# A change to a kernel

A Trainium2 kernel in Tile for eight cores. Each change is traced through the code before it is run; then its result is given, and at the end why.

## The inputs

From the reference program:

~~~python
kernel_name = 'mk_flamingo_gated_d1_seqx_r4_0ad9af'
~~~

The reference program's inputs, by name, type and shape, before any split over the cores:

~~~text
x: bfloat16 [64, 128, 256]
ctx_1024: bfloat16 [64, 128, 256]
g_xattn: bfloat16 [1]
g_ffn: bfloat16 [1]
L0_xattn_Wq: bfloat16 [256, 256]
L0_xattn_bq: bfloat16 [256]
L0_xattn_Wk: bfloat16 [256, 256]
L0_xattn_bk: bfloat16 [256]
L0_xattn_Wv: bfloat16 [256, 256]
L0_xattn_bv: bfloat16 [256]
L0_xattn_Wo: bfloat16 [256, 256]
L0_xattn_bo: bfloat16 [256]
L0_ffn_router_w1: bfloat16 [256, 128]
L0_ffn_router_w2: bfloat16 [128, 16]
L0_ffn_w1: bfloat16 [16, 256, 512]
L0_ffn_w2: bfloat16 [16, 256, 512]
L0_ffn_w3: bfloat16 [16, 512, 256]
~~~

## The kernel

This version passes the check below. Parts that the changes do not touch are left out, as marked.

~~~python
import numpy as np
import concourse.bass as bass
from concourse import mybir
from concourse.libnrt import PhysicalAddress, get_dma_mask_from_physical, logical_to_physical_core_id
BF = mybir.dt.bfloat16
FP16 = mybir.dt.float16
F32 = mybir.dt.float32
ACTF = mybir.ActivationFunctionType
OP = mybir.AluOpType
ET = mybir.EngineType
NB = 8
HB = 4
NE = 16
G = 2
GT = G * 128
CAP = 64
SAFE = 1e20
DEBUG = True
NEG = -3.0e38
def input_shard_spec():
    ax = ("core_a", "core_b", "hbm")
    return {"x": (ax, None, None), "ctx_1024": (ax, None, None)}
def _consts():
# ... lines 24 to 28 left out
    ang = t[None, :] * inv[i % 8][:, None]
    tab = np.where((rr < 16)[:, None], np.cos(ang), np.sin(ang))
    same = (r[:, None] // 32) == (r[None, :] // 32)
    m = same & ((r[:, None] % 16) == (r[None, :] % 16))
    e = np.eye(128, dtype=np.float32)
    f = np.concatenate([tab, tab * 0.25, m], axis=1).astype(np.float32)
    h = np.concatenate([np.broadcast_to(np.arange(128), (128, 128)), np.broadcast_to(np.arange(1, 65), (128, 64)), r[:, None]], axis=1).astype(np.float32)
    return e, f, h
LAT = {"PE": 210, "ACT": 190, "DVE": 130, "POOL": 110}
class Plan:
    def __init__(self, banks=8):
        self.steps, self.index, self.banks = [], {}, banks
    def add(self, name, eng, dur, fn, deps=(), acq=0, rel=(), tail=0, tab=None, grp=None, late=False):
        assert name not in self.index, name
        self.index[name] = len(self.steps)
        self.steps.append(dict(name=name, eng=eng, dur=dur, fn=fn, deps=tuple(deps), acq=acq, rel=tuple(rel), tail=tail, tab=tab, grp=grp, late=late))
    def order(self):
        n = len(self.steps)
# ... lines 47 to 53 left out
        def level(i):
            stack = [i]
            while stack:
                k = stack[-1]
                todo = [c for c in succ[k] if bl[c] is None]
                if todo:
                    stack.extend(todo)
                    continue
                stack.pop()
                st = steps[k]
                bl[k] = st["dur"] + max([st["tail"]] + [bl[c] + LAT[st["eng"]] for c in succ[k]])
        for i in range(n):
            level(i)
        holders, group = {}, {}
        for i, st in enumerate(steps):
            for r in st["rel"]:
                holders.setdefault(self.index[r], set()).add(i)
            if st["grp"] is not None:
                group.setdefault(st["grp"], set()).add(i)
        done, start, engt = [None] * n, [None] * n, {}
        free, releases, t = self.banks, [], 0.0
# ... lines 75 to 77 left out
        for i in range(n):
            if not left[i]:
                ready.setdefault(steps[i]["eng"], set()).add(i)
        count, tab, lock = 0, "any", set()
        while count < n:
            free += sum(c for x, c in releases if x <= t)
            releases = [x for x in releases if x[0] > t]
            hit = False
            for eng in ("PE", "ACT", "DVE", "POOL"):
                if engt.get(eng, 0.0) > t:
                    continue
                best = None
                for i in ready.get(eng, ()):
                    st = steps[i]
                    if rt[i] > t or free < st["acq"]:
                        continue
                    cost = 0
                    if eng == "ACT" and st["tab"]:
                        if lock and i not in lock and st["tab"] == "silu":
                            continue
                        if st["tab"] != "tanh" and tab not in ("any", st["tab"]):
                            cost = 1300
                    if best is None or bl[i] - cost > best[0]:
# ... lines 101 to 107 left out
                ready[eng].discard(i)
                free -= st["acq"]
                start[i], done[i] = t, t + cost + st["dur"]
                engt[eng] = done[i]
                if eng == "ACT" and st["tab"] in ("exp", "silu"):
                    tab = st["tab"]
                    if st["grp"] is not None:
                        lock = lock or set(group[st["grp"]])
                        lock.discard(i)
                for k in set(succ[i]):
                    left[k] -= 1
                    lat = LAT[eng] if (steps[k]["eng"] != eng or eng == "DVE") else 0
                    rt[k] = max(rt[k], done[i] + lat)
                    if not left[k]:
                        ready.setdefault(steps[k]["eng"], set()).add(k)
                for r in st["rel"]:
                    h = self.index[r]
                    if all(done[k] is not None for k in holders[h]):
                        releases.append((max(done[k] for k in holders[h]) + 150, steps[h]["acq"]))
            if not hit:
                nxt = [x for x in engt.values() if x > t] + [x for x, _ in releases]
# ... lines 129 to 132 left out
    def emit(self, switch=None):
        if DEBUG:
            idx, st, dn = self.order()
            print("PLAN", max(dn))
            for i in idx:
                print("PL %7.0f %7.0f %-4s %s" % (st[i], dn[i], self.steps[i]["eng"], self.steps[i]["name"]))
        for i in self.order()[0]:
            if self.steps[i]["late"] and switch:
                switch()
                switch = None
            self.steps[i]["fn"]()
def kernel(tc, ins, outs):
# ... lines 145 to 155 left out
    ):
# ... lines 157 to 162 left out
        BUFS = {"S": 3, "pj": 2, "ov": 2, "tk": 1}
        def ps(tag, dt=F32):
            n = 512 if dt == F32 else 1024
            if pp[1] is None:
                return pp[0].tile([128, n], dt, name="psb", tag="psb", bufs=8)
            return pp[1].tile([128, n], dt, name="ps" + tag, tag=tag, bufs=BUFS[tag])
        x_sb = iop.tile([128, NB, 256], BF, name="x_sb")
        c_sb = ap.tile([128, NB, 256], BF, name="c_sb", bufs=1)
        xd, cd = ins["x"], ins["ctx_1024"]
        ect = ap.tile([128, 128], F32, name="ect", bufs=1)
        fct = ap.tile([128, 384], F32, name="fct", bufs=1)
        hct = ap.tile([128, 193], F32, name="hct", bufs=1)
        wn = {nm: ap.tile([128, 2, 256], BF, name=f"wn_{nm}", bufs=1) for nm in "qkvo"}
        rows = ap.tile([1, 4, 256], BF, name="rows", bufs=1)
        gr = cp.tile([1, 2], BF, name="gr")
        def ldx(q, dst, src, b):
            q.dma_start(out=dst[:, b:b + G], in_=src[b:b + G].rearrange("b t d -> t b d"))
        def ldw(q, nm):
            q.dma_start(out=wn[nm][:], in_=ins[f"L0_xattn_W{nm}"][:, :].rearrange("(c p) d -> p c d", p=128))
        def ldr(q, j):
            q.dma_start(out=rows[:, j], in_=ins["L0_xattn_" + ("bq", "bk", "bv", "bo")[j]][:].unsqueeze(0))
# ... lines 184 to 191 left out
        ones_r = cp.tile([1, 128], BF, name="ones_r")
        nc.vector.memset(ones_r[:], 1.0)
        ones_c = cp.tile([128, 1], BF, name="ones_c")
        nc.vector.memset(ones_c[:], 1.0)
        flag = cp.tile([1, 1], mybir.dt.int32, name="flag")
        nhalf = cp.tile([128, 2], F32, name="nhalf")
        nc.vector.memset(nhalf[:], -0.5)
        wz = cp.tile([128, 256], BF, name="wz")
        nc.vector.memset(wz[:], 0.0)
        wps = ps("S")
        def keep_warm(n=1):
            for _ in range(n):
                nc.tensor.matmul(wps[:, 0:256], lhsT=wz[:, 0:128], rhs=wz[:], start=True, stop=True)
        keep_warm(12)
        warm = cp.tile([1, 1], F32, name="warm")
# ... lines 207 to 218 left out
        rw1 = cp.tile([128, 2, 128], BF, name="rw1")
        nc.sync.dma_start(out=rw1[:], in_=ins["L0_ffn_router_w1"][:, :].rearrange("(c p) d -> p c d", p=128))
        rw2 = cp.tile([128, 16], BF, name="rw2")
        nc.sync.dma_start(out=rw2[:], in_=ins["L0_ffn_router_w2"][:, :])
        w1s, w2s, w3s = [], [], []
        for e in range(NE):
            a = wp.tile([128, 2, 512], BF, name=f"w1_{e}")
            b = wp.tile([128, 2, 512], BF, name=f"w2_{e}")
            c = wp.tile([128, 4, 256], BF, name=f"w3_{e}")
# ... lines 228 to 233 left out
        pidx_t = cp.tile([128, 1], F32, name="pidx")
        pidx = pidx_t[:]
        ident = cp.tile([128, 128], BF, name="ident")
        identh = cp.tile([128, 128], FP16, name="identh")
        mt = cp.tile([128, 128], BF, name="mt")
        itok = cp.tile([128, 128], BF, name="itok")
        iotc = cp.tile([128, 64], BF, name="iotc")
        nc.vector.tensor_copy(ident[:], ect[:])
        def lnstats(srcs):
            n = len(srcs)
            mv = wk.tile([128, 2, 2], F32, name="bmv", tag="bmv", bufs=6)
            rs = wk.tile([128, 2], F32, name="brs", tag="brs", bufs=6)
            ve = wk.tile([128, 2], F32, name="bve", tag="bve", bufs=6)
            for j, src in enumerate(srcs):
                st = wk.tile([128, 6], F32, name="bst", tag="bst", bufs=8)
                nc.vector.bn_stats(st[:], src)
                nc.vector.bn_aggr(mv[:, j], st[:])
            nc.gpsimd.tensor_scalar(ve[:, 0:n], mv[:, 0:n, 1], 1e-5, None, OP.add)
            nc.gpsimd.tensor_tensor(rs[:, 0:n], ve[:, 0:n], nhalf[:, 0:n], OP.pow)
            return mv, rs
        xn = ap.tile([128, NB, 256], FP16, name="xn", bufs=1)
        def xln(grp):
            mv, rs = lnstats([x_sb[:, G * grp + j] for j in range(G)])
            for j in range(G):
                b = G * grp + j
                nc.vector.tensor_scalar(xn[:, b], x_sb[:, b], mv[:, j, 0:1], rs[:, j:j + 1], OP.subtract, OP.mult)
        def add_xln(pl, g):
            T = {}
            def st():
                T["mv"] = wk.tile([128, 2, 2], F32, name="bmv", tag="bmv", bufs=6)
                sts = []
                for j in range(G):
                    q = wk.tile([128, 6], F32, name="bst", tag="bst", bufs=8)
                    nc.vector.bn_stats(q[:], x_sb[:, G * g + j])
                    sts.append(q)
                for j in range(G):
                    nc.vector.bn_aggr(T["mv"][:, j], sts[j][:])
            def pw():
                T["rs"] = wk.tile([128, 2], F32, name="brs", tag="brs", bufs=6)
                ve = wk.tile([128, 2], F32, name="bve", tag="bve", bufs=6)
                nc.gpsimd.tensor_scalar(ve[:], T["mv"][:, :, 1], 1e-5, None, OP.add)
                nc.gpsimd.tensor_tensor(T["rs"][:], ve[:], nhalf[:], OP.pow)
            def nm():
                for j in range(G):
                    b = G * g + j
                    nc.vector.tensor_scalar(xn[:, b], x_sb[:, b], T["mv"][:, j, 0:1], T["rs"][:, j:j + 1], OP.subtract, OP.mult)
# ... lines 280 to 284 left out
        def wtrans(nm):
            t = ps("S", BF)
            v = t[:, 0:512].rearrange("p (c e) -> p c e", c=2)
            for e2 in range(2):
                for dc in range(2):
                    nc.tensor.transpose(v[:, dc, e2 * 128:(e2 + 1) * 128], wn[nm][:, e2, dc * 128:(dc + 1) * 128], ident[:])
            return v
        waug = {}
        for nm in ("k", "q"):
            v = wtrans(nm).rearrange("p c (h i) -> p (c h) i", i=16)
            wa = cp.tile([128, 2, 512], BF, name=f"waug_{nm}")
# ... lines 296 to 301 left out
        raug = ap.tile([1, 2, 512], BF, name="raug", bufs=1)
# ... lines 303 to 312 left out
        bcol = cp.tile([128, 12], F32, name="bcol")
        nc.vector.tensor_copy(bcol[:, 0:8], bps[:, 0:8])
        wvT = cp.tile([128, 2, 256], BF, name="wvT")
        nc.scalar.copy(wvT[:], wtrans("v"))
        woT = cp.tile([128, 2, 256], BF, name="woT")
# ... lines 318 to 323 left out
        tg = cp.tile([128, 2], F32, name="tg")
        nc.scalar.activation(tg[:], bcol[:, 10:12], ACTF.Tanh)
        nc.scalar.mul(woT[:], wo_ps, tg[:, 0:1])
        bvc = cp.tile([128, 2], BF, name="bvc")
        nc.vector.tensor_copy(bvc[:], bcol[:, 8:10])
        tgbo = cp.tile([1, 256], BF, name="tgbo")
        def add_consts(pl):
            T = {}
            def bo():
                T["b"] = ps("ov")
                for c in range(2):
                    nc.tensor.matmul(T["b"][0:1, 0:256], lhsT=bvc[:, c:c + 1], rhs=woT[:, c], start=(c == 0), stop=(c == 1))
            def be():
                nc.vector.scalar_tensor_tensor(tgbo[:], rows[:, 3], tg[0:1, 0:1], T["b"][0:1, 0:256], OP.mult, OP.add)
            pl.add("LA", "PE", 280, bo, ["k00"], acq=1)
            pl.add("LB", "DVE", 390, be, ["LA"], rel=["LA"])
            pl.add("LC", "POOL", 1400, later_consts, ["XP3"])
        ones64 = cp.tile([32, 128], F32, name="ones64")
        v_all = md.tile([128, NB, 16, 17], BF, name="v_all")
        qab_all = md.tile([128, 4, 4, G, 128], BF, name="qab_all")
        kr_all = md.tile([128, 4, 4, G, 128], BF, name="kr_all")
        L_all = md.tile([32, 4, 128], F32, name="L_all")
        m8_all = md.tile([32, 4, 8, 8], F32, name="m8_all")
        sm_all = md.tile([32, 4, 8], F32, name="sm_all")
        ex_all = md.tile([32, 4, 128], F32, name="ex_all")
        rw2p = cp.tile([128, G, 32], BF, name="rw2p")
# ... lines 350 to 352 left out
        def later_consts():
            nc.gpsimd.tensor_copy(pidx, hct[:, 192:193])
            nc.gpsimd.tensor_copy(itok[:], hct[:, 0:128])
            nc.gpsimd.tensor_copy(iotc[:], hct[:, 128:192])
            for b in range(G):
                nc.gpsimd.tensor_copy(rw2p[:, b, 16 * b:16 * b + 16], rw2[:])
        x1 = iop.tile([128, NB, 256], F32, name="x1")
        h16 = iop.tile([128, NB, 256], FP16, name="h16")
        zr = iop.tile([128, NB, 16], F32, name="zr")
        B = {}
        def add_proj(pl, g):
            b0 = g * G
            T = {}
            def tr(dt, key, src, idm):
                def f():
                    t = ps("pj", dt)
                    v = t[:, 0:512].rearrange("p (c j t) -> p c j t", c=2, j=G)
                    for j in range(G):
                        for c in range(2):
                            nc.tensor.transpose(v[:, c, j], src[:, b0 + j, c * 128:(c + 1) * 128], idm[:])
                    T[key] = v
                return f
            def ev(key, dt):
                def f():
                    d = ap.tile([128, 2, G, 128], dt, name=key, tag=key)
                    nc.vector.tensor_copy(d[:], T[key])
                    B[key, g] = d
                return f
            prev = g - 2
            pl.add(f"Tc{g}", "PE", 270, tr(BF, "cT", c_sb, ident), acq=1)
            pl.add(f"Tce{g}", "DVE", 331, ev("cT", BF), [f"Tc{g}"] + ([f"V{prev}"] if prev >= 0 else []), rel=[f"Tc{g}"])
            pl.add(f"Tx{g}", "PE", 270, tr(FP16, "xnT", xn, identh), [f"XN{g}"] if g else [], acq=1)
            pl.add(f"Txe{g}", "DVE", 331, ev("xnT", FP16), [f"Tx{g}"] + ([f"q{m}{prev}" for m in range(4)] if prev >= 0 else []), rel=[f"Tx{g}"])
            def bufs():
                if ("kab", g) not in B:
                    B["qab", g] = qab_all[:, g]
                    B["kab", g] = ap.tile([128, 4, G, 128], BF, name="kab", tag="kab", bufs=1)
                    B["kr", g] = kr_all[:, g]
            def mm(nm, key, m):
                def f():
                    t = ps("pj")
                    for c in range(2):
                        nc.tensor.matmul(t[:, 0:GT], lhsT=waug[nm][:, c, m * 128:(m + 1) * 128], rhs=B[key, g][:, c].rearrange("p b t -> p (b t)"), start=(c == 0), stop=(c == 1))
                    T[nm, m] = t
                return f
            def rope(nm, m):
                def f():
                    bufs()
                    tab, bc = (tabk, 4) if nm == "k" else (tabq, 0)
                    nc.vector.scalar_tensor_tensor(B[nm + "ab", g][:, m], T[nm, m][:, 0:GT].rearrange("p (b t) -> p b t", b=G), bcol[:, bc + m:bc + m + 1], tab.unsqueeze(1).broadcast_to([128, G, 128]), OP.add, OP.mult)
                return f
            def ropea(m):
                def f():
                    kb = ap.tile([128, G, 128], F32, name="kb", tag="kb", bufs=2)
                    nc.scalar.activation(kb[:].rearrange("p b t -> p (b t)"), T["k", m][:, 0:GT], ACTF.Identity, bias=bcol[:, 4 + m:5 + m])
                    T["kb", m] = kb
                return f
            def ropep(m):
                def f():
                    bufs()
                    nc.gpsimd.tensor_tensor(B["kab", g][:, m], T["kb", m][:], tabk.unsqueeze(1).broadcast_to([128, G, 128]), OP.mult)
                return f
            pq = [f"R{h}{g - 1}" for h in range(2)] if g else []
            for m in range(4):
                pl.add(f"k{m}{g}", "PE", 262, mm("k", "cT", m), [f"Tce{g}"], acq=1)
                if g > 0:
                    pl.add(f"ka{m}{g}", "ACT", 360, ropea(m), [f"k{m}{g}"] + ([f"ka{(m - 1) % 4}{g - (m == 0)}"] if (g, m) > (1, 0) else []) + ([f"ke{(m - 2) % 4}{g - (m < 2)}"] if (g, m) > (1, 1) else []), rel=[f"k{m}{g}"])
                    pl.add(f"ke{m}{g}", "POOL", 690, ropep(m), [f"ka{m}{g}"] + pq)
                else:
                    pl.add(f"ke{m}{g}", "DVE", 400, rope("k", m), [f"k{m}{g}"] + pq, rel=[f"k{m}{g}"])
                pl.add(f"q{m}{g}", "PE", 262, mm("q", "xnT", m), [f"Txe{g}"], acq=1)
                pl.add(f"qe{m}{g}", "DVE", 400, rope("q", m), [f"q{m}{g}"], rel=[f"q{m}{g}"])
            def krm(h):
                def f():
                    t = ps("pj")
                    nc.tensor.matmul(t[:], lhsT=mt[:], rhs=B["kab", g][:, 2 * h:2 * h + 2].rearrange("p m b t -> p (m b t)"), start=True, stop=True)
                    T["kr", h] = t
                return f
            def kre(h):
                def f():
                    nc.scalar.copy(B["kr", g][:, 2 * h:2 * h + 2].rearrange("p m b t -> p (m b t)"), T["kr", h][:])
                return f
            for h in range(2):
                pl.add(f"R{h}{g}", "PE", 262, krm(h), [f"ke{2 * h}{g}", f"ke{2 * h + 1}{g}"], acq=1)
                pl.add(f"Re{h}{g}", "ACT", 478, kre(h), [f"R{h}{g}"], rel=[f"R{h}{g}"])
            def vm():
                t = ps("pj")
                for j in range(G):
                    for c in range(2):
                        nc.tensor.matmul(t[:, j * 256:(j + 1) * 256], lhsT=B["cT", g][:, c, j], rhs=wvT[:, c], start=(c == 0), stop=(c == 1))
                T["v"] = t
            def ve():
                nc.scalar.copy(v_all[:, b0:b0 + 2, :, 0:16], T["v"][:].rearrange("p (b h i) -> p b h i", b=G, i=16))
            pl.add(f"V{g}", "PE", 524, vm, [f"Tce{g}"], acq=1)
            pl.add(f"Ve{g}", "ACT", 478, ve, [f"V{g}"], rel=[f"V{g}"])
        def add_scores(pl, b):
            g, j = divmod(b, G)
            T = {}
            def s_mm(h):
                def f():
                    B.setdefault(("pt", b), [None] * 4)
                    qab, kr = qab_all[:, g], kr_all[:, g]
                    for k in (2 * h, 2 * h + 1):
                        T[k] = ps("S")
                    for m in range(4):
                        for k in (2 * h, 2 * h + 1):
                            nc.tensor.matmul(T[k][:, m * 128:(m + 1) * 128], lhsT=kr[32 * k:32 * k + 32, m, j], rhs=qab[32 * k:32 * k + 32, m, j], start=True, stop=True)
                return f
            def ex(k):
                def f():
                    B["pt", b][k] = md.tile([128, 4, 128], BF, name="pt", tag="pt", bufs=6)
                    nc.scalar.activation(B["pt", b][k][:].rearrange("p m t -> p (m t)"), T[k][:], ACTF.Exp)
                return f
            def av(k):
                def f():
                    if k == 0:
                        T["a"] = ps("tk")
                    for m in range(4):
                        hh = 4 * m + k
                        nc.tensor.matmul(T["a"][:, hh * 17:hh * 17 + 17], lhsT=B["pt", b][k][:, m], rhs=v_all[:, b, hh], start=True, stop=True)
                return f
            def rc():
                T["v"] = T["a"][:, 0:272].rearrange("p (h i) -> p h i", i=17)
                nc.vector.reciprocal(zr[:, b].unsqueeze(2), T["v"][:, :, 16:17])
            def on():
                if j == 0:
                    B["o", g] = wk.tile([128, G, 256], BF, name="o", tag="o", bufs=3)
                nc.vector.tensor_tensor(B["o", g][:, j].rearrange("p (h i) -> p h i", i=16), T["v"][:, :, 0:16], zr[:, b].unsqueeze(2).broadcast_to([128, 16, 16]), OP.mult)
            src = [f"Re{h}{g}" for h in range(2)] + [f"qe{m}{g}" for m in range(4)]
            for h in range(2):
                n = 2 * b + h
                pl.add(f"S{b}{h}", "PE", 400, s_mm(h), src + ([f"S{(n - 1) // 2}{(n - 1) % 2}"] if n else []) + ([f"E{(n - 2) // 2}{2 * (n % 2) + kk}" for kk in range(2)] if n > 1 else []), acq=2)
                for k in (2 * h, 2 * h + 1):
                    pl.add(f"E{b}{k}", "ACT", 478, ex(k), [f"S{b}{h}"] + ([f"AV{(4 * b + k - 6) // 4}{(4 * b + k - 6) % 4}"] if 4 * b + k >= 6 else []) + ([f"E{(4 * b + k - 1) // 4}{(k - 1) % 4}"] if b + k else []), rel=[f"S{b}{h}"], tab="exp", grp=g, tail=8000 if b < 4 else 0)
            for k in range(4):
                pl.add(f"AV{b}{k}", "PE", 110, av(k), [f"E{b}{k}", f"Ve{g}"] + ([f"AV{b}0"] if k else [f"E{b}{kk}" for kk in range(3)]), acq=1 if k == 0 else 0)
            pl.add(f"Z{b}", "DVE", 165, rc, [f"AV{b}{k}" for k in range(4)])
            pl.add(f"N{b}", "DVE", 335, on, [f"Z{b}"] + ([f"N{b - 1}"] if j else []), rel=[f"AV{b}0"])
        TO = {}
        def add_out(pl, g, part, direct=False):
            b0 = g * G
            T = TO.setdefault(g, {})
            def D(*names):
                return [n for n in names if n in pl.index]
            def ot():
                t = ps("tk", BF)
                T["o"] = t[:, 0:512].rearrange("p (c j t) -> p c j t", c=2, j=G)
                for j in range(G):
                    for c in range(2):
                        nc.tensor.transpose(T["o"][:, c, j], B["o", g][:, j, c * 128:(c + 1) * 128], ident[:])
            def ote():
                T["oT"] = wk.tile([128, 2, G, 128], BF, name="oT", tag="oT", bufs=1)
                nc.vector.tensor_copy(T["oT"][:], T["o"])
            def xm():
                t = T["x"] = ps("tk")
                for j in range(G):
                    tj = t[:, j * 256:(j + 1) * 256]
                    nc.tensor.matmul(tj, lhsT=ident[:], rhs=x_sb[:, b0 + j], start=True, stop=False)
                    nc.tensor.matmul(tj, lhsT=ones_r[:, 0:128], rhs=tgbo[:], start=False, stop=False)
                    for c in range(2):
                        nc.tensor.matmul(tj, lhsT=T["oT"][:, c, j], rhs=woT[:, c], start=False, stop=(c == 1))
            def xe():
                nc.scalar.copy(x1[:, b0:b0 + G].rearrange("p j d -> p (j d)"), T["x"][:])
            def st():
                T["st"] = [wk.tile([128, 6], F32, name="bst", tag="bst", bufs=8) for _ in range(G)]
                for j in range(G):
                    nc.vector.bn_stats(T["st"][j][:], T["x"][:, j * 256:(j + 1) * 256] if direct else x1[:, b0 + j])
            def ag():
                T["mv"] = wk.tile([128, 2, 2], F32, name="bmv", tag="bmv", bufs=6)
                for j in range(G):
                    nc.vector.bn_aggr(T["mv"][:, j], T["st"][j][:])
            def pw():
                T["rs"] = wk.tile([128, 2], F32, name="brs", tag="brs", bufs=6)
                ve = wk.tile([128, 2], F32, name="bve", tag="bve", bufs=6)
                nc.gpsimd.tensor_scalar(ve[:], T["mv"][:, :, 1], 1e-5, None, OP.add)
                nc.gpsimd.tensor_tensor(T["rs"][:], ve[:], nhalf[:], OP.pow)
            def hn():
                for j in range(G):
                    nc.vector.tensor_scalar(h16[:, b0 + j], x1[:, b0 + j], T["mv"][:, j, 0:1], T["rs"][:, j:j + 1], OP.subtract, OP.mult)
            def ht():
                t = ps("tk", FP16)
                T["h"] = t[:, 0:512].rearrange("p (c j t) -> p c j t", c=2, j=G)
                for j in range(G):
                    for c in range(2):
                        nc.tensor.transpose(T["h"][:, c, j], h16[:, b0 + j, c * 128:(c + 1) * 128], identh[:])
            def hte():
                T["hT"] = wk.tile([128, 2, G, 128], FP16, name="hT", tag="hT", bufs=1)
                nc.vector.tensor_copy(T["hT"][:], T["h"])
            def rt():
                t = T["r"] = ps("tk")
                for c in range(2):
                    nc.tensor.matmul(t[:, 0:GT], lhsT=rw1[:, c], rhs=T["hT"][:, c].rearrange("p b t -> p (b t)"), start=(c == 0), stop=(c == 1))
            def th():
                T["r2"] = wk.tile([128, GT], F32, name="r2", tag="r2", bufs=1)
                nc.scalar.activation(T["r2"][:], T["r"][:, 0:GT], ACTF.Tanh, scale=0.5)
            def r2():
                nc.vector.scalar_tensor_tensor(T["r2"][:], T["r2"][:], 1.0, T["r"][:, 0:GT], OP.add, OP.mult)
            def rh():
                T["rh"] = wk.tile([128, G, 128], BF, name="rh", tag="rh", bufs=1)
                nc.vector.tensor_copy(T["rh"][:].rearrange("p b t -> p (b t)"), T["r2"][:])
            def rl():
                T["rl"] = wk.tile([128, G, 128], BF, name="rl", tag="rl", bufs=1)
                nc.gpsimd.tensor_tensor(T["rl"][:].rearrange("p b t -> p (b t)"), T["r2"][:], T["rh"][:].rearrange("p b t -> p (b t)"), OP.subtract)
            def lp():
                t = T["l"] = ps("tk")
                n = 0
                for rr in ("rh", "rl"):
                    for j in range(G):
                        nc.tensor.matmul(t[0:32, 0:128], lhsT=rw2p[:, j], rhs=T[rr][:, j], start=(n == 0), stop=(n == 3))
                        n += 1
            def lg():
                B["tk", g] = (L_all[:, g], m8_all[:, g], sm_all[:, g], ex_all[:, g])
                nc.vector.tensor_copy(L_all[:, g], T["l"][0:32, 0:128])
            def mx():
                L, m8, sm, ex = B["tk", g]
                nc.vector.max(m8[:, 0], L)
                nc.vector.tensor_scalar(sm[:, 0:1], m8[:, 0, 0:1], -0.25, None, OP.mult)
            def exf():
                L, m8, sm, ex = B["tk", g]
                nc.scalar.activation(ex, L, ACTF.Tanh, bias=sm[:, 0:1], scale=0.25)
            def exd():
                L, m8, sm, ex = B["tk", g]
                T["d"] = wk.tile([32, 128], F32, name="exd", tag="exd", bufs=1)
                nc.gpsimd.tensor_scalar(T["d"][:], ex, -1.0, 1.0, OP.mult, OP.add)
            def exq():
                L, m8, sm, ex = B["tk", g]
                nc.vector.reciprocal(T["d"][:], T["d"][:])
                nc.vector.scalar_tensor_tensor(ex, ex, 1.0, T["d"][:], OP.add, OP.mult, accum_out=sm[:, 1:2])
            if "O" in part:
                pl.add(f"OT{g}", "PE", 270, ot, D(f"N{b0}", f"N{b0 + 1}"), acq=1)
                pl.add(f"OTe{g}", "DVE", 331, ote, [f"OT{g}"] + D(f"X{g - 1}"), rel=[f"OT{g}"])
                pl.add(f"X{g}", "PE", 1050, xm, [f"OTe{g}"] + D("LB"), acq=1)
                pl.add(f"Xe{g}", "ACT", 478, xe, [f"X{g}"], rel=[f"X{g}"], tail=4000)
            if direct:
                pl.add(f"ST{g}", "DVE", 662, st, [f"X{g}"], rel=[f"X{g}"])
            if "H" not in part:
                return
# ... lines 590 to 593 left out
            pl.add(f"HN{g}", "DVE", 646, hn, D(f"PW{g}", f"Xe{g}"))
            pl.add(f"HT{g}", "PE", 270, ht, [f"HN{g}"], acq=1)
            pl.add(f"HTe{g}", "DVE", 331, hte, [f"HT{g}"] + D(f"RT{g - 1}"), rel=[f"HT{g}"])
            pl.add(f"RT{g}", "PE", 262, rt, [f"HTe{g}"] + D("LC"), acq=1)
            pl.add(f"TH{g}", "ACT", 264, th, [f"RT{g}"] + D(f"RL{g - 1}"), tab="tanh")
            pl.add(f"R2{g}", "DVE", 335, r2, [f"TH{g}"], rel=[f"RT{g}"])
            pl.add(f"RH{g}", "DVE", 202, rh, [f"R2{g}"] + D(f"LP{g - 1}"))
            pl.add(f"RL{g}", "POOL", 623, rl, [f"RH{g}"])
            pl.add(f"LP{g}", "PE", 300, lp, [f"RL{g}"], acq=1)
            pl.add(f"LG{g}", "DVE", 198, lg, [f"LP{g}"], rel=[f"LP{g}"])
            pl.add(f"MX{g}", "DVE", 400, mx, [f"LG{g}"])
            pl.add(f"EA{g}", "ACT", 300, exf, [f"MX{g}"], tab="tanh")
            pl.add(f"EB{g}", "POOL", 450, exd, [f"EA{g}"])
            pl.add(f"EX{g}", "DVE", 530, exq, [f"EB{g}"])
        XTs, iws = {}, {}
        def add_topk(pl, q, tag):
            b0 = G * q
            T = {}
            def rnd(r):
                def f():
                    L, m8, sm, ex = B["tk", q]
                    cur = T.get("cur", L)
                    if r:
                        nc.vector.max(m8[:, r], cur[:])
                    nx = wk.tile([32, 128], F32, name="tkw", tag="tkw")
                    nc.vector.match_replace(nx[:], m8[:, r], cur[:], NEG)
                    T["cur"] = nx
                return f
            def mk():
                L, m8, sm, ex = B["tk", q]
                T["mask"] = wk.tile([32, 128], F32, name="mask", tag="mask", bufs=1)
                nc.vector.tensor_tensor(T["mask"][:], T["cur"][:], L, OP.not_equal)
                T["cum"] = wk.tile([32, 128], F32, name="cum", tag="cum", bufs=1)
                nc.vector.tensor_tensor_scan(T["cum"][:], ones64[:], T["mask"][:], 0.0, OP.mult, OP.add)
                T["pw"] = wk.tile([32, 2, 128], BF, name="pw", tag="pw", bufs=1)
                nc.vector.tensor_tensor(T["pw"][:, 0], T["cum"][:], T["mask"][:], OP.mult)
            def wt():
                L, m8, sm, ex = B["tk", q]
                me = wk.tile([32, 128], F32, name="me", tag="me", bufs=1)
                nc.vector.scalar_tensor_tensor(me[:], ex, 1.0, T["mask"][:], OP.mult, OP.mult, accum_out=sm[:, 2:3])
                nc.vector.scalar_tensor_tensor(sm[:, 3:4], sm[:, 1:2], 1e-9, sm[:, 2:3], OP.mult, OP.add)
                nc.vector.reciprocal(sm[:, 4:5], sm[:, 3:4])
                nc.vector.tensor_scalar(T["pw"][:, 1], me[:], sm[:, 4:5], tg[0:32, 1:2], OP.mult, OP.mult)
            def tr(k):
                def f():
                    T["tp", k] = ps(tag, BF)
                    nc.tensor.transpose(T["tp", k][:, 0:32], T["pw"][:, k], ident[0:32, 0:32])
                return f
            def pte():
                T["pT"] = wk.tile([128, NE, G], BF, name="pT", tag="pT", bufs=1)
                nc.vector.tensor_copy(T["pT"][:], T["tp", 0][:, 0:32].rearrange("p (b e) -> p e b", b=G))
                T["sel"] = wk.tile([128, NE, G, CAP], BF, name="sel", tag="sel", bufs=1)
            def rwe():
                T["RW"] = wk.tile([128, NE, 4], BF, name="RW", tag="RW", bufs=1)
                nc.vector.tensor_copy(T["RW"][:, :, 0], pidx.broadcast_to([128, NE]))
                nc.vector.tensor_copy(T["RW"][:, :, 1:3], T["tp", 1][:, 0:32].rearrange("p (b e) -> p e b", b=G))
            def selm(e0):
                def f():
                    nc.vector.tensor_tensor(T["sel"][:, e0:e0 + 4], iotc[:].unsqueeze(1).unsqueeze(1).broadcast_to([128, 4, G, CAP]), T["pT"][:, e0:e0 + 4].unsqueeze(3).broadcast_to([128, 4, G, CAP]), OP.is_equal)
                return f
            def gm(e0, c):
                def f():
                    t = T["g"] = ps(tag)
                    tv = t[:].rearrange("p (e b c) -> p e b c", e=4, b=G)
                    for j in range(G):
                        nc.tensor.matmul(tv[:, :, j], lhsT=h16[:, b0 + j, c * 128:(c + 1) * 128], rhs=T["sel"][:, e0:e0 + 4, j], start=True, stop=True)
                    T["g", e0, c] = tv
                return f
            def ge(e0, c):
                def f():
                    if (q, e0) not in XTs:
                        XTs[q, e0] = wk.tile([128, 4, 2, G, CAP], FP16, name="XT", tag="XT", bufs=5)
                    nc.scalar.copy(XTs[q, e0][:, :, c], T["g", e0, c])
                return f
            def ipm():
                ip = ps(tag)
                T["ip"] = ip[:, 0:64].rearrange("p (j k) -> p j k", k=4)
                for e in range(NE):
                    nc.tensor.matmul(T["ip"][:, e, 0:3], lhsT=T["sel"][:, e].rearrange("p b c -> p (b c)"), rhs=T["RW"][:, e, 0:3], start=True, stop=True)
            def ipe():
                if q not in iws:
                    iws[q] = wk.tile([128, 2, NE], F32, name="iw", tag="iw", bufs=2)
                iw = iws[q]
                nc.vector.tensor_copy(iw[:, 0], T["ip"][:, :, 0])
                nc.vector.tensor_copy(iw[0:64, 1], T["ip"][0:64, :, 1])
                nc.vector.tensor_copy(iw[64:128, 1], T["ip"][64:128, :, 2])
            first = [f"MX{q}"] if f"MX{q}" in pl.index else []
            def D(*names):
                return [n for n in names if n in pl.index]
            for r in range(8):
                pl.add(f"t{r}{q}", "DVE", 330 if r == 0 else 660, rnd(r), [f"t{r - 1}{q}"] if r else first)
            pl.add(f"mk{q}", "DVE", 900, mk, [f"t7{q}"] + D(f"tp0{q - 1}", f"tp1{q - 1}"))
            pl.add(f"tp0{q}", "PE", 60, tr(0), [f"mk{q}"], acq=1)
            pl.add(f"pT{q}", "DVE", 131, pte, [f"tp0{q}"] + D(f"ip{q - 1}"), rel=[f"tp0{q}"])
            for e0 in range(0, NE, 4):
                pl.add(f"sel{e0}{q}", "DVE", 602, selm(e0), [f"pT{q}"], tail=50000 - 1000 * e0 if q == 0 else 0)
                for c in range(2):
                    pl.add(f"g{e0}_{c}{q}", "PE", 262, gm(e0, c), [f"sel{e0}{q}"] + ([f"HN{q}"] if first else []), acq=1)
                    pl.add(f"ge{e0}_{c}{q}", "ACT", 478, ge(e0, c), [f"g{e0}_{c}{q}"] + (D(f"Gv{e0 - 1}") if q == 1 and e0 else []), rel=[f"g{e0}_{c}{q}"], tail=6000)
            pl.add(f"wt{q}", "DVE", 800, wt, [f"mk{q}"] + ([f"EX{q}"] if first else []))
            pl.add(f"tp1{q}", "PE", 60, tr(1), [f"wt{q}"], acq=1)
            pl.add(f"RW{q}", "DVE", 180, rwe, [f"tp1{q}"] + D(f"ip{q - 1}"), rel=[f"tp1{q}"])
            pl.add(f"ip{q}", "PE", 450, ipm, [f"RW{q}", f"sel12{q}"], acq=1)
            pl.add(f"iw{q}", "DVE", 300, ipe, [f"ip{q}"], rel=[f"ip{q}"], tail=6000)
        def add_flag(pl):
            T = {}
            for nm in ("mn", "mx", "gd"):
                T[nm] = wk.tile([128, 1], BF if nm == "gd" else F32, name="f" + nm, bufs=1)
            zf = zr[:].rearrange("p b h -> p (b h)")
            def f1():
                nc.vector.tensor_reduce(T["mn"][:], zf, mybir.AxisListType.X, OP.min)
                nc.vector.tensor_reduce(T["mx"][:], zf, mybir.AxisListType.X, OP.max)
                nc.vector.tensor_scalar(T["mn"][:], T["mn"][:], 1e-20, None, OP.is_ge)
                nc.vector.scalar_tensor_tensor(T["gd"][:], T["mx"][:], SAFE, T["mn"][:], OP.is_le, OP.mult)
            def f2():
                T["p"] = ps("tk")
                nc.tensor.matmul(T["p"][0:1, 0:1], lhsT=T["gd"][:], rhs=ones_c[:], start=True, stop=True)
            def f3():
                nc.vector.tensor_copy(flag[:], T["p"][0:1, 0:1])
            pl.add("F1", "DVE", 800, f1, [f"Z{b}" for b in range(NB)])
            pl.add("F2", "PE", 60, f2, ["F1"], acq=1)
            pl.add("F3", "DVE", 100, f3, ["F2"], rel=["F2"], tail=6000)
        def redo(o0):
            with tc.sbuf_pool(name="ra", bufs=1) as ra, tc.psum_pool(name="pra", bufs=2) as pp[1]:
                with tc.For_i(0, 4) as i:
                    ql = ra.tile([128, 4, G, 128], BF, name="ql")
                    kl = ra.tile([128, 4, G, 128], BF, name="kl")
                    vl = ra.tile([128, G, 16, 17], BF, name="vl")
                    xl = ra.tile([128, G, 256], BF, name="xl")
                    ol = ra.tile([128, G, 256], BF, name="ol")
                    nc.vector.tensor_copy(ql[:].unsqueeze(1), qab_all[:, bass.ds(i, 1)])
                    nc.vector.tensor_copy(kl[:].unsqueeze(1), kr_all[:, bass.ds(i, 1)])
                    nc.vector.tensor_copy(vl[:], v_all[:, bass.ds(i * 2, 2)])
                    nc.vector.tensor_copy(xl[:], x_sb[:, bass.ds(i * 2, 2)])
                    for j in range(G):
                        pts = []
                        for k in range(4):
                            t = ps("S")
                            for m in range(4):
                                nc.tensor.matmul(t[:, m * 128:(m + 1) * 128], lhsT=ql[32 * k:32 * k + 32, m, j], rhs=kl[32 * k:32 * k + 32, m, j], start=True, stop=True)
                            mxt = ra.tile([128, 4], F32, name="mxt", bufs=2)
                            nc.vector.tensor_reduce(mxt[:], t[:].rearrange("p (m k) -> p m k", m=4), mybir.AxisListType.X, OP.max)
                            nc.vector.tensor_scalar(mxt[:], mxt[:], -1.0, None, OP.mult)
                            p = ra.tile([128, 4, 128], BF, name="p", bufs=2)
                            for m in range(4):
                                nc.scalar.activation(p[:, m], t[:, m * 128:(m + 1) * 128], ACTF.Exp, bias=mxt[:, m:m + 1])
                            t = ps("pj", BF)
                            for m in range(4):
                                nc.tensor.transpose(t[:, m * 128:(m + 1) * 128], p[:, m], ident[:])
                            pk = ra.tile([128, 4, 128], BF, name="pk", bufs=4)
                            nc.scalar.copy(pk[:].rearrange("p m t -> p (m t)"), t[:, 0:512])
                            pts.append(pk)
                        a = ps("tk")
                        for hh in range(16):
                            nc.tensor.matmul(a[:, hh * 17:hh * 17 + 17], lhsT=pts[hh % 4][:, hh // 4], rhs=vl[:, j, hh], start=True, stop=True)
                        av = a[:, 0:272].rearrange("p (h i) -> p h i", i=17)
                        z = ra.tile([128, 16], F32, name="z", bufs=2)
                        nc.vector.reciprocal(z[:].unsqueeze(2), av[:, :, 16:17])
                        nc.vector.tensor_tensor(ol[:, j].rearrange("p (h i) -> p h i", i=16), av[:, :, 0:16], z[:].unsqueeze(2).broadcast_to([128, 16, 16]), OP.mult)
                    t = ps("tk", BF)
# ... lines 754 to 757 left out
                    oT = ra.tile([128, 2, G, 128], BF, name="oTl")
# ... lines 759 to 767 left out
            with tc.sbuf_pool(name="rb", bufs=1) as rb, tc.psum_pool(name="prb", bufs=2) as pp[1]:
# ... lines 769 to 772 left out
                for e0 in range(0, NE, 4):
                    XTs[0, e0] = rb.tile([128, 4, 2, G, CAP], FP16, name=f"XTr{e0}")
                iws[0] = rb.tile([128, 2, NE], F32, name="iwr")
# ... lines 776 to 779 left out
                for e in range(NE):
                    gv = [ps("S"), ps("pj")]
# ... lines 782 to 785 left out
                    sg = rb.tile([128, 512], F32, name="sgr", bufs=2)
                    nc.scalar.activation(sg[:], gv[0][:], ACTF.Silu)
                    a = rb.tile([128, 4, 128], BF, name="ar", bufs=2)
# ... lines 789 to 792 left out
                    eo = rb.tile([128, 256], BF, name="eor", bufs=2)
                    nc.scalar.copy(eo[:], t[:, 0:256])
                    sl = rb.tile([128, 128], BF, name="slr", bufs=2)
                    nc.vector.tensor_scalar(sl[:], itok[:], iws[0][:, 0, e:e + 1], iws[0][:, 1, e:e + 1], OP.is_equal, OP.mult)
                    for b2 in range(2):
                        nc.tensor.matmul(acc[b2][:, 0:256], lhsT=sl[64 * b2:64 * b2 + 64], rhs=eo[64 * b2:64 * b2 + 64], start=(e == 0), stop=(e == NE - 1))
                for b2 in range(2):
                    nc.vector.tensor_tensor(o0[:, b2], acc[b2][:, 0:256], x1[:, b2], OP.add)
# ... lines 801 to 808 left out
        def side(q):
            pl = Plan()
            if q == 2:
                add_out(pl, 2, "H")
            add_topk(pl, q, "tk")
            if q == 2:
                add_out(pl, 3, "H")
            return pl.steps
        def add_ffn(pl):
            F = {"eo": {}}
            def gm(e, nm, w):
                def f():
                    d = F[nm, e] = ps("S")
                    for f in range(4):
                        for k in range(2):
                            nc.tensor.matmul(d[:, f * 128:(f + 1) * 128], lhsT=w[:, k, f * 128:(f + 1) * 128], rhs=XTs[0, e // 4 * 4][:, e % 4, k].rearrange("p b c -> p (b c)"), start=(k == 0), stop=(k == 1))
                return f
            def si(e):
                def f():
                    F["sg", e] = fp[0].tile([128, 512], F32, name="sg", tag="sg", bufs=3)
                    nc.scalar.activation(F["sg", e][:], F["g", e][:], ACTF.Silu)
                return f
            def am(e):
                def f():
                    F["a", e] = fp[0].tile([128, 4, 128], BF, name="a", tag="a", bufs=4)
                    nc.vector.tensor_tensor(F["a", e][:].rearrange("p f n -> p (f n)"), F["sg", e][:], F["v", e][:], OP.mult)
                return f
            def dn(e):
                def f():
                    t = F["d", e] = ps("pj")
                    for f in range(4):
                        nc.tensor.matmul(t[:, 0:256], lhsT=F["a", e][:, f], rhs=w3s[e][:, f], start=(f == 0), stop=(f == 3))
                return f
            def eo(e):
                def f():
                    F["eo"][e] = fp[0].tile([128, 256], BF, name="eo", tag="eo", bufs=8)
                    nc.scalar.copy(F["eo"][e][:], F["d", e][:, 0:256])
                return f
            def se(h):
                def f():
                    if h % 2 == 0:
                        F["sel", h // 2] = fp[0].tile([128, 4, 128], BF, name="selT", tag="selT", bufs=4)
                    for e in (2 * h, 2 * h + 1):
                        nc.gpsimd.tensor_scalar(F["sel", e // 4][:, e % 4], itok[:], iws[0][:, 0, e:e + 1], iws[0][:, 1, e:e + 1], OP.is_equal, OP.mult)
                return f
            def cb(e):
                def f():
                    if e == 0:
                        F["acc"] = [ps("ov"), ps("ov")]
                    for x in (e, e + 1):
                        for b2 in range(2):
                            nc.tensor.matmul(F["acc"][b2][:, 0:256], lhsT=F["sel", x // 4][64 * b2:64 * b2 + 64, x % 4], rhs=F["eo"][x][64 * b2:64 * b2 + 64], start=(x == 0), stop=(x == NE - 1))
                return f
            def oo():
                for b2 in range(2):
                    nc.vector.tensor_tensor(o0[:, b2], F["acc"][b2][:, 0:256], x1[:, b2], OP.add)
            gone = ["LB", "LC"] + [f"{n}{m}3" for n in ("ke", "qe") for m in range(4)] + [f"R{h}3" for h in range(2)] + ["V3"]
            for e in range(NE):
                def P(*names):
                    return [n for n in names if n in pl.index]
                pl.add(f"Gg{e}", "PE", 530, gm(e, "g", w1s[e]), [f"ge{e // 4 * 4}_{c}0" for c in range(2)] + P(f"Gv{e - 1}", f"A{e - 2}"), acq=1)
                pl.add(f"Gv{e}", "PE", 530, gm(e, "v", w2s[e]), [f"Gg{e}"], acq=1)
                pl.add(f"SI{e}", "ACT", 478, si(e), [f"Gg{e}"] + P(f"A{e - 3}") + (gone if e == 0 else ["SI0"]), rel=[f"Gg{e}"], tab="silu", late=True)
                pl.add(f"A{e}", "DVE", 602, am(e), [f"SI{e}", f"Gv{e}"] + P(f"D{e - 4}"), rel=[f"Gv{e}"], late=True)
                pl.add(f"D{e}", "PE", 530, dn(e), [f"A{e}"] + P(f"D{e - 1}"), acq=1)
                pl.add(f"EO{e}", "ACT", 264, eo(e), [f"D{e}"] + P(f"CB{(e - 8) // 2 * 2}"), rel=[f"D{e}"], late=True)
                if e % 2:
                    pl.add(f"SE{e // 2}", "POOL", 1200, se(e // 2), ["iw0", "SI0"] + P(f"SE{e // 2 - 1}"), late=True)
                    pl.add(f"CB{e - 1}", "PE", 260, cb(e - 1), [f"EO{e - 1}", f"EO{e}", f"SE{e // 2}"] + P(f"CB{e - 3}"), acq=2 if e == 1 else 0)
            pl.add("OO", "DVE", 662, oo, [f"CB{NE - 2}"], rel=["CB0"])
        def selt(iw, selT, es):
            for e in es:
                nc.vector.tensor_scalar(selT[:, e], itok[:], iw[:, 0, e:e + 1], iw[:, 1, e:e + 1], OP.is_equal, OP.mult)
        def ffn(q, side):
            iw = iws[q]
            selT = fpool.tile([128, NE, 128], BF, name="selT", tag="selT", bufs=2)
            acc = [ps("ov"), ps("ov")]
            eos = {}
            def combine(es):
                for e in es:
                    for b2 in range(2):
                        nc.tensor.matmul(acc[b2][:, 0:256], lhsT=selT[64 * b2:64 * b2 + 64, e], rhs=eos[e][64 * b2:64 * b2 + 64], start=(e == 0), stop=(e == NE - 1))
            def down(e, a):
                t = ps("pj")
                for f in range(4):
                    nc.tensor.matmul(t[:, 0:256], lhsT=a[:, f], rhs=w3s[e][:, f], start=(f == 0), stop=(f == 3))
                eo = fpool.tile([128, 256], BF, name="eo", tag="eo", bufs=8)
                nc.scalar.copy(eo[:], t[:, 0:256])
                eos[e] = eo
            pend = []
            for e in range(NE):
                g = ps("S"); v = ps("pj")
# ... lines 901 to 904 left out
                sg = fpool.tile([128, 512], F32, name="sg", tag="sg", bufs=3)
                nc.scalar.activation(sg[:], g[:], ACTF.Silu)
                a = fpool.tile([128, 4, 128], BF, name="a", tag="a", bufs=4)
# ... lines 908 to 916 left out
                for st in side[n * e:n * e + n]:
                    st["fn"]()
            for st in side[n * NE:]:
                st["fn"]()
            combine(range(8, 12))
# ... lines 922 to 924 left out
            o = os[q] = wk.tile([128, G, 256], BF, name="o", tag="o", bufs=3)
            for b2 in range(2):
                nc.vector.tensor_tensor(o[:, b2], acc[b2][:, 0:256], x1[:, 2 * q + b2], OP.add)
        def arms():
            for arm in tc.SwitchCoreId([ET.Pool], n=256):
                node = int(arm) // 128
                lg = arm.logical
                rank = lg % 8
                lg0 = (lg - rank) % 128
                phys = [logical_to_physical_core_id(lg0 + r, node, trn_type="TRN2") for r in range(8)]
                masks = [get_dma_mask_from_physical(phys[r], phys[0]) for r in range(8)]
                yield rank, PhysicalAddress.from_phys(phys[0], node_id=node), masks
        def send(q, cc):
            o = os[q][:]
            nc.sync.dma_start(out=out[2 * q:2 * q + 2].rearrange("b t d -> t b d"), in_=o)
            for rank, pa, masks in arms():
                if rank == 0:
                    cc.wait_entry_barrier(synchronizes=[land[q]])
                    if q == 3:
                        tot = sum(bin(masks[r]).count("1") for r in range(1, 8))
                        for h in range(4):
                            cc.wait_inc(cc.sems[h], tot, acquire=[land[h]])
                            for r in range(1, 8):
                                lb = 8 * r + h * 2
                                nc.gpsimd.dma_start(out[lb:lb + 2], land[h, r - 1])
                else:
                    cc.remote_dma(land[q, rank - 1].rearrange("b t d -> t b d"), o, remote_sem=cc.sems[q], pid=pa.pnc, routing_id=pa.rid, dma_engine_mask=masks[rank])
        pl = Plan(banks=8)
        fp = [None]
        os = {}
        o0 = os[0] = iop.tile([128, G, 256], BF, name="o0")
# ... lines 956 to 962 left out
        for g in range(4):
            add_out(pl, g, "OH" if g < 2 else "O", direct=(g == 0))
        add_topk(pl, 0, "pj")
        add_ffn(pl)
        add_topk(pl, 1, "pj")
        add_flag(pl)
        def switch():
            apc.__exit__(None, None, None)
            fpc = tc.sbuf_pool(name="ffn0", bufs=1, reuse_waits="tile")
            fp[:] = [fpc.__enter__(), fpc]
        with tc.manual_schedule(engines={ET.PE, ET.Activation, ET.DVE, ET.Pool}):
            pl.emit(switch)
        fp[1].__exit__(None, None, None)
# ... lines 976 to 979 left out
        with tc.sbuf_pool(name="ffn", bufs=1, reuse_waits="tile") as fpool, tc.psum_pool(name="psf", bufs=2, reuse_waits="tile") as ppf:
            pp[1] = ppf
            land = nc.dram_tensor("land", [4, 7, 2, 128, 256], BF)
            with tc.collective(replica_groups=[list(range(8))], shared_outs=[land[:, :, :, :, :]], sems=4) as cc:
                send(0, cc)
                for q in range(1, 4):
                    ffn(q, side(q + 1) if q < 3 else [])
                    send(q, cc)
        mdc.__exit__(None, None, None)
~~~

## The check

Each version is built for the chip and then run in the instruction-level simulator with its race detector on. The run must end, and the outputs must be finite and agree with the reference within bounds. A version can fail by a data race, a semaphore race, a deadlock, NaN or inf, wrong values, a read of memory that it has not written, or a refusal by the build. The simulator fills memory that was never written with NaN and refuses most reads of bytes that still belong to an earlier tile. Tile gives a tile its slot at its first write; tiles of one tag take their slots in the order in which the code first writes them, while other ready work may be reordered; a deadlock over slots is found when the kernel is built.

## Change 1, to the kernel above

~~~diff
--- before.py
+++ after.py
@@ -483,7 +483,7 @@
                 n = 2 * b + h
                 pl.add(f"S{b}{h}", "PE", 400, s_mm(h), src + ([f"S{(n - 1) // 2}{(n - 1) % 2}"] if n else []) + ([f"E{(n - 2) // 2}{2 * (n % 2) + kk}" for kk in range(2)] if n > 1 else []), acq=2)
                 for k in (2 * h, 2 * h + 1):
-                    pl.add(f"E{b}{k}", "ACT", 478, ex(k), [f"S{b}{h}"] + ([f"AV{(4 * b + k - 6) // 4}{(4 * b + k - 6) % 4}"] if 4 * b + k >= 6 else []) + ([f"E{(4 * b + k - 1) // 4}{(k - 1) % 4}"] if b + k else []), rel=[f"S{b}{h}"], tab="exp", grp=g, tail=8000 if b < 4 else 0)
+                    pl.add(f"E{b}{k}", "ACT", 478, ex(k), [f"S{b}{h}"] + ([f"AV{(4 * b + k - 6) // 4}{(4 * b + k - 6) % 4}"] if 4 * b + k >= 6 else []) + ([f"E{(4 * b + k - 1) // 4}{(k - 1) % 4}"] if b + k else []), rel=[f"S{b}{h}"], tab="exp", grp=g, tail=36000 - 3000 * b)
             for k in range(4):
                 pl.add(f"AV{b}{k}", "PE", 110, av(k), [f"E{b}{k}", f"Ve{g}"] + ([f"AV{b}0"] if k else [f"E{b}{kk}" for kk in range(3)]), acq=1 if k == 0 else 0)
             pl.add(f"Z{b}", "DVE", 165, rc, [f"AV{b}{k}" for k in range(4)])
~~~

### Trace

1. There is one hunk, in `add_scores`, on the `pl.add` of `E{b}{k}`.
   - It keeps `grp=g`.
   - It replaces `tail=8000 if b < 4 else 0` with `tail=36000 - 3000 * b`.
   - Function, deps, `rel`, `tab`, tiles and shapes stay the same. Only planner order can move: PSUM tag `psb` (8 slots), SBUF tags `pt`, `XT`, `o`, `sg`, `a`, `eo`, `tkw`, and the point where `switch()` closes the `ap` pool.

2. Tail values. b=0 gives 36000, b=3 gives 27000, b=7 gives 15000, all positive. `level` reads `max([st["tail"]] + ...)`, so only the priority `bl` rises, for E and for its ancestors S, qe, Re and the projections. No dependency is derived from it.

3. Does the group still work in `order`? `if st["grp"] is not None` still holds for the E steps, so `group` is filled as before. The lookup `group[st["grp"]]` sits behind the same test, so there is no KeyError. `lock` is still set at the first Exp of a group, and `if lock and i not in lock and st["tab"] == "silu"` still holds a Silu back until the group's Exps are planned. A Silu may, as before, stand between the Exps of two groups at a planned cost of 1300. On the chip this means extra table loads: the Trainium skill's ScalarE page says a load is placed before every activation that needs another set. Values hold.

4. Can Silu now come before users of the closed pool? `switch()` runs before the first `late` step. A0 and SE0 need SI0, EO0 needs A0 through D0, and later SI carry `["SI0"]`, so SI0 is the first late step. Its deps hold `gone`: LB, LC, ke03..ke33, qe03..qe33, R03, R13, V3.
   - `cT` of group 3 is last read by k and V; k precedes ke.
   - `xnT` is read by q, which precedes qe.
   - `kab` is read by R; `kb` by ke.
   - `rows` is read by LB, `hct` by LC.
   Scores that run later use `pt`, `qab_all`, `kr_all` and `v_all`, all from `md`, which closes at the end. The lock is not what protects `ap`; for LB, LC and group 3, `gone` does.

5. `pt` has 6 buffers. E(n) depends on AV(n-6): E12 (n=6) on AV00, E40 (n=16) on AV22, E73 (n=31) on AV61. Reuse is an edge, independent of priority. E also stays chained to its predecessor.

6. FFN tags: `sg` 3 by `A{e-3}`, `a` 4 by `D{e-4}`, `eo` 8 by `CB{(e-8)//2*2}`, `selT` 4 tiles in 4 buffers. `XT` has 5: four for q=0, the fifth for q=1 e0=0, then `Gv{e0-1}` gates ge4, ge8, ge12. All are edges.

7. `o` has 3 buffers and four tiles (g=0..3). The fourth is first written at N6 and reuses the slot that OT0 reads; no edge N6→OT0 exists. OT0 needs N0 and N1 and leads to topk 0, whose `sel` tail is 50000, above any E tail, so it should be planned long before N6.

8. Can the bank count lock up? At most two S are open (S(n) needs E of n-2): 4 banks. Gg0, Gv0, Gg1, Gv1 can hold 4 more while SI0 waits on `gone`. Then E(n) could need an AV{b}0 that wants a ninth bank. This state needs `ge*0` of topk 0 finished while a projection of group 3 is not. The new tails lift those projections (group 3 feeds E6 and E7, tails 18000 and 15000, formerly 0), so `gone` tends to finish earlier relative to the FFN. With `gone` done and the lock empty, SI0 runs and frees banks. The state remains possible in principle, but the printed lines do not show it reached.

9. CB0 takes 2 banks until OO. EO frees D without needing CB until e=8; SI and A free G banks without acquiring. With `gone` done, banks return and CB0 can be served. Score banks return through E, and AV{b}0 is only issued after E{b}0..2, so its holder needs no further S for its own block.

10. `tkw` is shared by the two top-k chains with the pool's default buffers, a count that is left out. The q=0 chain carries tail 50000 and both chains run on DVE. Interleaving was already open through the 130 ns gaps, and nothing printed decides it.

11. The other plans (`side`) contain no scores and are unaffected. No space grows.

12. Forecast: only the order moves, and correctness rests on explicit edges. The riskiest access is Silu of the FFN writing the pool that replaces `ap` while Exps are still pending, and `(gone if e == 0 else ["SI0"])` covers LB, LC and group 3 there. A planner or slot lock-up is the remaining possibility.

Verdict before the run: it passes the check (chance of passing: 80 in 100).

### Result

The version read memory that it had not written, or went out of bounds.

~~~text
concourse.bass_interp.WorkerFailure: Worker process crashed during simulation: 1 (exit code 1), 2 (exit code 1), 3 (exit code 1), 4 (exit code 1), 5 (exit code 1), 6 (exit code 1), 7 (exit code 1), 8 (exit code 1)
Worker 1 raised RuntimeError: Attempt to read data for sbuf tensor sel_1708 (id: 278) accessed memory that's potentially conflicting with
- sel_1195 (line 645, id: 215)
(The other workers' errors are in this exception's `raised`, and on stderr.)
~~~

## Trying a fix

A read of `sel_1708` touches bytes still owned by `sel_1195`. Both names fit the `sel` tile of `pte`, one buffer; likely top-k 1 after top-k 0. Each `gm` reads only its own slice, which its step waits for, but `ipm` reads all sixteen experts while `ip{q}` waits for `sel12{q}` alone. For q=1 that step ranks first: 602+130+450+210+300+6000 = 7692 against 7682 for sel0, sel4, sel8. Once RW1 is done, ip1 can start 130 after sel12, when at most one other slice has been emitted; the rest still hold the old tile. The new `tail=` reorders the plan and likely brought RW1 early enough. The repair must make all four writers precede `ip`. The same slip: `pT{q}` opens the next `sel` without waiting for the gathers that read the old one.

~~~diff
--- before.py
+++ after.py
@@ -685,5 +685,5 @@
             pl.add(f"mk{q}", "DVE", 900, mk, [f"t7{q}"] + D(f"tp0{q - 1}", f"tp1{q - 1}"))
             pl.add(f"tp0{q}", "PE", 60, tr(0), [f"mk{q}"], acq=1)
-            pl.add(f"pT{q}", "DVE", 131, pte, [f"tp0{q}"] + D(f"ip{q - 1}"), rel=[f"tp0{q}"])
+            pl.add(f"pT{q}", "DVE", 131, pte, [f"tp0{q}"] + D(f"ip{q - 1}", *[f"g{e0}_{c}{q - 1}" for e0 in range(0, NE, 4) for c in range(2)]), rel=[f"tp0{q}"])
             for e0 in range(0, NE, 4):
                 pl.add(f"sel{e0}{q}", "DVE", 602, selm(e0), [f"pT{q}"], tail=50000 - 1000 * e0 if q == 0 else 0)
@@ -694,5 +694,5 @@
             pl.add(f"tp1{q}", "PE", 60, tr(1), [f"wt{q}"], acq=1)
             pl.add(f"RW{q}", "DVE", 180, rwe, [f"tp1{q}"] + D(f"ip{q - 1}"), rel=[f"tp1{q}"])
-            pl.add(f"ip{q}", "PE", 450, ipm, [f"RW{q}", f"sel12{q}"], acq=1)
+            pl.add(f"ip{q}", "PE", 450, ipm, [f"RW{q}"] + [f"sel{e0}{q}" for e0 in range(0, NE, 4)], acq=1)
             pl.add(f"iw{q}", "DVE", 300, ipe, [f"ip{q}"], rel=[f"ip{q}"], tail=6000)
         def add_flag(pl):
~~~

With all four slices as dependencies, `ip` is emitted after every write it reads, whatever the priorities, and the next `sel` opens only after the last gather of the old one. No tile or bank is added and no cycle arises, since the q=0 gathers do not depend on top-k 1. The new edges shift priorities slightly, and `tp01` may hold its bank longer. A second ordering gap, such as over `tkw` or `exd`, could still show; that is less likely than a pass. Chance of passing: 83 in 100.

The patched version passed the check.

The pass bears out the missing edges on `ip{q}`. The added `pT{q}` waits guard slot reuse, and no run tested them alone; the patched version was not run on a chip. That the changed line brought `RW1` early is a guess, since the schedule is not printed. The patch cures the fault and keeps the change. It gives up only plan freedom. `EB{g}` has a similar gap over `exd`, with no edge on `EX{g-1}`.

## Why change 1 failed

The rule, from the code and the message: Tile orders accesses as emitted, so a planned reader needs edges, direct or through other steps, to every step that writes what it reads. For q=0 the falling tails put `sel12` last; for q=1 only the schedule kept `ip1` behind the other writers. A chip would be harmed (not run): `ip1` would multiply stale q=0 selections.

The trace in hindsight. No step visited `ip{q}`. Step 6 listed the reused tags `sg`, `a`, `eo`, `selT` and `XT` but left out `sel` with `bufs=1`, as did step 1's list, and step 12 then claimed that "correctness rests on explicit edges". Comparing what `ipm` reads with its deps would have shown one edge for four writers.

Step 7 came close with "`sel` tail is 50000"; that holds only for `e0` = 0 of q=0. The expression `50000 - 1000 * e0 if q == 0 else 0` shows an order held by tails for q=0 and by no tail for q=1.

In the passing kernel the order was likely kept because `RW1` (180+130+6960 = 7270) ranks below the `sel` steps and ran after them. Step 2 was right that the tails move only priorities, yet the new order exposed the gap. Step 8's lock-up did not occur: the program reached simulation.

To carry over. When a change alters the priorities of a planned schedule, check for each reader of a tile written by several steps that its dependencies name every writer, or that the writers are chained, since an order held only by priorities can flip.
